# A change to a kernel

A Trainium2 kernel in raw Bass. Each change is traced through the code before it is run; then its result is given, and at the end why.

## The inputs

From the reference program:

~~~python
kernel_name = 'mk_vit_tower_d1_tok_img2048_r4_6f97e8'
~~~

The reference program's inputs, by name, type and shape:

~~~text
x: float32 [16, 256, 64, 2]
L0_tok_log_dt: float32 [256]
L0_tok_B_ri: float32 [256, 64, 2]
L0_tok_inv_A_real: float32 [256, 64]
L0_tok_A_imag: float32 [256, 64]
L0_attn_wq: float32 [512, 512]
L0_attn_wk: float32 [512, 512]
L0_attn_wv: float32 [512, 512]
L0_attn_wo: float32 [512, 512]
L0_ffn_router_w: float32 [32, 512]
L0_ffn_e_bias: float32 [32]
L0_ffn_W_gate: float32 [32, 512, 256]
L0_ffn_W_up: float32 [32, 512, 256]
L0_ffn_W_down: float32 [32, 256, 512]
L0_ffn_shared_gate: float32 [512, 512]
L0_ffn_shared_up: float32 [512, 512]
L0_ffn_shared_down: float32 [512, 512]
~~~

## The kernel

This version passes the check below. Parts that the changes do not touch are left out, as marked.

~~~python
import numpy as np
import concourse.bass as bass
from concourse import mybir
from contextlib import ExitStack
F32 = mybir.dt.float32
BF16 = mybir.dt.bfloat16
F32R = mybir.dt.float32r
I32 = mybir.dt.int32
U32 = mybir.dt.uint32
ALU = mybir.AluOpType
ACT = mybir.ActivationFunctionType
AX = mybir.AxisListType
P = 128
NB, S, D = 16, 256, 512
T = NB * S
NT = T // P
# ... lines 17 to 21 left out
START = 4
# ... lines 23 to 28 left out
def start(eng, made):
    for s in made:
        eng.sem_inc(s, START)
class Chain:
    def __init__(self, eng, sem):
        self.eng, self.sem, self.base, self.n = eng, sem, 0, 0
# ... lines 35 to 37 left out
    def wait(self):
        self.eng.wait_ge(self.sem, self.base + self.n + START)
# ... lines 40 to 42 left out
    def enter(self, i, per):
        self.outer, self.per = self.base + self.n, per
        self.base, self.n = self.outer + i * per, 0
    def leave(self, trips):
        assert self.n == self.per, (self.n, self.per)
        self.base, self.n = self.outer + self.per * trips, 0
def state_space(nc, c_in, params, h_dram):
    with ExitStack() as ctx:
        sb = lambda name, shape, dt=F32: ctx.enter_context(nc.sbuf_tensor(name, shape, dt))
# ... lines 52 to 76 left out
        def _(sp):
            start(sp, made)
            sp.dma_start(prm[:, :, :], params[:, :, :]).then_inc(prm_in, 16)
            with sp.Fori(0, NCHUNK // 2) as i:
                for u in range(2):
                    sp.wait_ge(c_free[u], i + START)
                    sp.dma_start(cin[:, u], c_in[:, bass.ds(i * (2 * JG) + u * JG, JG), :, :]).then_inc(c_loaded[u], 16)
        @block.scalar
        def _(act):
# ... lines 86 to 88 left out
            with act.Fori(0, NCHUNK // 2) as i:
                for u in range(2):
# ... lines 91 to 96 left out
                    for h2 in range(2):
                        for a in range(NHI):
                            p0 = h2 * 64 + a * NB
                            j0 = i * (2 * JG) + u * JG
                            dst = h_dram.rearrange("(c j e) d -> e c j d", c=NB, e=2)[
                                h2, :, bass.ds(j0, JG), a * LO:(a + 1) * LO]
# ... lines 103 to 106 left out
        def _(dve):
# ... lines 108 to 163 left out
            with dve.Fori(0, NCHUNK // 2) as i:
                ch.enter(i, 2 * 39)
                for u in range(2):
                    js = bass.ds(i * (2 * JG) + u * JG, JG)
# ... lines 168 to 174 left out
                    dve.sem_inc(c_free[u], 1)
# ... lines 176 to 181 left out
                    dve.sem_inc(qw_ready[u], 1)
                ch.leave(NCHUNK // 2)
        @block.tensor
        def _(pe):
            with pe.Fori(0, NCHUNK // 2) as i:
                for u in range(2):
                    pe.wait_ge(qw_ready[u], i + 1 + START)
                    pe.wait_ge(kout_ready[u], i * 4 + START)
                    pe.sem_inc(pe_turns, 1)
# ... lines 191 to 203 left out
def layernorm_stats(nc, ctx, name):
    sb = lambda n, shape: ctx.enter_context(nc.sbuf_tensor(name + n, shape, F32))
    return sb("_stat", [P, NT, 6]), sb("_mv", [P, NT, 2]), sb("_rstd", [P, NT])
def attention(nc, res, h_dram, wqkvo, rope_tab, ident_in, identb_in, mask_in, headmask_in):
    with ExitStack() as ctx:
        sb = lambda name, shape, dt=F32: ctx.enter_context(nc.sbuf_tensor(name, shape, dt))
# ... lines 210 to 267 left out
        def turns(eng, body, enter=None, leave=None):
            body(Turn("first", -1))
            with eng.Fori(0, LOOP) as i:
                if enter:
                    enter(i)
                body(Turn("loop", i))
# ... lines 274 to 287 left out
        def _(pool):
            def body(t):
                if t.projects():
# ... lines 291 to 295 left out
                    pool.sem_inc(pool_pace, 1)
# ... lines 297 to 344 left out
        def _(dve):
# ... lines 346 to 351 left out
            for k in range(NT):
# ... lines 353 to 356 left out
            for k in range(NT):
                ch.did(v.bn_aggr(mv[:, k, :], stat[:, k, :]))
            ch.wait()
            dve.sem_inc(rstd_ready, 1)
# ... lines 361 to 363 left out
            dve.sem_inc(setup, 1)
            def body(t):
                G = lambda g: t.b * NG + g
                B1 = t.b + 1
                for g in range(NG):
                    if t.attends():
# ... lines 370 to 375 left out
                        if g == 0:
                            for u in range(2):
                                n, before = t.pj(f"O{u}")
                                dve.wait_ge(pj_full[n], before + 1 + START)
                                slot = res[:, bass.ds(t.b * 2 + u, 1), :] if t.kind == "loop" else res[:, t.b * 2 + u:t.b * 2 + u + 1, :]
                                v.tensor_tensor(slot, pj[n][:, :].unsqueeze(1), slot, ALU.add).then_inc(pj_free[n], 1)
                    if g == 0 and t.projects():
                        for u in range(2):
                            k = B1 * 2 + u
                            at = (lambda a: a[:, bass.ds(k, 1)]) if t.kind == "loop" else (lambda a: a[:, k:k + 1])
                            src = res[:, bass.ds(k + 2, 1), :] if t.kind == "loop" else res[:, k + 2:k + 3, :]
# ... lines 387 to 424 left out
            with dve.Fori(0, LOOP) as i:
                ch.enter(i, NG * (3 + 1) + 4 * 3)
                body(Turn("loop", i))
# ... lines 428 to 498 left out
                            last = nc.tensor.transpose(pta[:, h, :], p0[:, h, :], ident[:])
                        last.then_inc(pta_full, 1)
                        pe.wait_ge(p_ready, G(g) * 2 + 2 + START)
                        pe.wait_ge(ptb_free, G(g) + START)
                        for h in range(GH):
                            last = nc.tensor.transpose(ptb[:, h, :], p1[:, h, 0:P], ident[:])
                        last.then_inc(ptb_full, 1)
                        pe.wait_ge(pta_free, G(g) * 2 + 1 + START)
                        for h in range(GH):
                            last = nc.tensor.transpose(pta[:, h, :], p1[:, h, P:S], ident[:])
                        last.then_inc(pta_full, 1)
                        if g == 0:
                            pe.wait_ge(vcur_ready, t.b + 1 + START)
                        pe.wait_ge(ptb_free, G(g) + 1 + START)
                        pe.wait_ge(oT_ready, G(g) + START)
                        for k in range(2):
                            if k == 1:
                                pe.wait_ge(pta_free, G(g) * 2 + 2 + START)
                            for h in range(GH):
                                rows = slice(32 * h, 32 * h + 32)
                                head = slice((g * GH + h) * DH, (g * GH + h + 1) * DH)
                                src = pt1[:, h, :] if k else pt0[:, h, :]
                                cols = slice(P, S) if k else slice(0, S)
                                mm(od[rows, 0, cols], vcur[:, k, head], src, start=(k == 0), stop=(k == 1), skip_group_check=True)
                                last = mm(od[rows, 1, cols], ones[:], src, start=False, stop=(k == 1), skip_group_check=True)
                        last.then_inc(od_full, 1)
            turns(pe, body)
            pe.wait_ge(oT_ready, NB * NG + START)
            n, before = Turn("last", NB - 1).pj("O0")
            for u in range(2):
                pe.wait_ge(pj_free[u], before + 1 + START)
                out_proj(u, u)
NE, NGRP, GE = 32, 8, 4
TOPG, TOPK = 3, 4
CAP = -(-5 * T // (4 * NE))
HALF = CAP // 2
DI = 256
ROUTE_SCALE = 2.5
PER_BLOCK = 82
FAR = 1 << 20
def feed_forward(nc, res, rw_in, bias_in, ident_in, tri_in, ones_in, iota_in, shared_w, xn_dram, table, out):
    TQ = 4
    TB = TQ * P
    NBLK = T // TB
    with ExitStack() as ctx:
        sb = lambda name, shape, dt=F32: ctx.enter_context(nc.sbuf_tensor(name, shape, dt))
        sem, made = semaphores(nc, ctx)
        rw = sb("rw", [P, NG, NE])
        rwh = sb("rwh", [P, NG, NE], F32R)
        rwl = sb("rwl", [P, NG, NE], F32R)
        bias = sb("bias", [P, NE])
        ident = sb("ident2", [P, P])
        tri = sb("tri", [P, P], BF16)
        ones = sb("ones2", [P, P], BF16)
        iota = sb("iota", [P, 3, NE])
        w = sb("w_shared", [P, 3, NG, D])
        wh = sb("wh_shared", [P, 3, NG, D], F32R)
        wl = sb("wl_shared", [P, 3, NG, D], F32R)
        stat, mv = sb("stat2", [P, TQ, 6]), sb("mv2", [P, TQ, 2])
        vare, half, rstd = sb("vare2", [P, TQ]), sb("half2", [P, TQ]), sb("rstd2", [P, TQ])
        xn = sb("xn2", [P, TQ, D])
        xh = sb("xh2", [P, NG, TB], F32R)
        xl = sb("xl2", [P, NG, TB], F32R)
        lgT = sb("lgT", [NE, TB])
        score = sb("score", [P, TQ, NE])
        sc = sb("sc", [P, TQ, NE])
        ga = sb("ga", [P, 4, TQ * NGRP])
        gs = sb("gs", [P, TQ, NGRP])
        gpick = sb("gpick", [P, 2, TQ, NGRP])
        gmask = sb("gmask", [P, TQ, NGRP])
        gcand = sb("gcand", [P, TQ, NGRP])
        best = sb("best", [P, 2, TQ])
        cand = sb("cand", [P, 2, TQ, NE])
        oh = sb("oh", [P, TOPK, TQ, NE])
        picked = sb("picked", [P, TQ, TOPK, NE])
        chosenb = sb("chosenb", [P, TQ, NE], BF16)
        place = sb("place", [P, TQ, NE])
        carry = sb("carry", [P, NE])
        wsel = sb("wsel", [P, TQ, TOPK])
        wsum = sb("wsum", [P, TQ])
# ... lines 579 to 585 stand in the diff
        hh = sb("hh", [P, NG, TB], F32R)
        hl = sb("hl", [P, NG, TB], F32R)
        ys = sb("ys", [P, 2, D])
        bank = lambda name, shape: ctx.enter_context(nc.psum_tensor(name, shape, F32))
        tp = [bank("tp0", [P, TB]), bank("tp1", [P, TB])]
        pg = [bank(f"pg{u}", [P, TB]) for u in range(2)]
        pu = [bank(f"pu{u}", [P, TB]) for u in range(2)]
        py = [bank(f"py{u}", [P, D]) for u in range(2)]
        two = lambda name: [sem(f"{name}{u}") for u in range(2)]
        small_in, w_in, w_split, chain = sem("small_in"), [sem(f"w_in{k}") for k in range(3)], sem("w_split"), sem("ffn_dve")
        wh_done, pool_set, empty_out = sem("wh_done"), sem("pool_set"), sem("empty_out")
        mv_ready, rstd_ready, xn_ready, xn_stored = sem("mv_ready"), sem("rstd_ready"), sem("xn2_ready"), sem("xn2_stored")
        tp_full, tp_free, xh_ready = two("tp_full"), two("tp_free"), sem("xh_ready")
        lgT_ready, score_ready, chosen_ready = sem("lgT_ready"), sem("score_ready"), sem("chosen_ready")
        gu_full, sg_ready, h_ready, hf_ready, hh_ready = two("gu_full"), two("sg_ready"), sem("h_ready"), two("hf_ready"), sem("hh_ready")
        py_full, py_free, ys_free = two("py_full"), two("py_free"), two("ys_free")
        slots_ready, scattered, out_stored = sem("slots_ready"), sem("scattered"), sem("out_stored")
        pace_p, pace_a = sem("ffn_pool_pace"), sem("ffn_act_pace")
        slots_out = ctx.enter_context(nc.semaphore("slots_out"))
        block = ctx.enter_context(nc.Block())
        def turns(eng, body, enter=None, leave=None):
            body("first", -1)
            with eng.Fori(0, NBLK - 1) as i:
                if enter:
                    enter(i)
                body("loop", i)
                if leave:
                    leave()
# ... lines 614 to 622 stand in the diff
            for dst, src in ((ident, ident_in), (rw, rw_in), (bias, bias_in), (tri, tri_in), (ones, ones_in), (iota, iota_in)):
                sp.dma_start(dst[:], src[:]).then_inc(small_in, 16)
            for k in range(3):
                sp.dma_start(w[:, k], shared_w[:, k]).then_inc(w_in[k], 16)
            sp.wait_ge(pool_set, 2 + START)
            sp.dma_start(table.rearrange("(p s) c -> p (s c)", p=P), empty[:]).then_inc(empty_out, 16)
            xrows = xn_dram.rearrange("(t p) d -> p t d", p=P)
            rows = out.rearrange("(t p) d -> p t d", p=P)
            def body(kind, n):
                if kind != "last":
                    sp.wait_ge(xn_ready, (n + 1) * TQ + TQ + START)
                    dst = xrows[:, bass.ds(n * TQ + TQ, TQ), :] if kind == "loop" else xrows[:, 0:TQ, :]
                    sp.dma_start(dst, xn[:]).then_inc(xn_stored, 16)
                if kind != "first":
                    for u in range(2):
                        sp.wait_ge(ys_free[u], n * 2 + 2 + START)
                    at = bass.ds(n * TQ, TQ) if kind == "loop" else slice(n * TQ, n * TQ + TQ)
                    src = bass.ds(n * TQ + 2, TQ) if kind == "loop" else slice(n * TQ + 2, n * TQ + 2 + TQ)
                    sp.dma_start(rows[:, at, :], res[:, src, :]).then_inc(out_stored, 16)
            turns(sp, body)
            sp.wait_ge(xn_stored, 16 * NBLK + START)
            sp.wait_ge(out_stored, 16 * NBLK + START)
            sp.wait_ge(empty_out, 16 + START)
        @block.gpsimd
        def _(pool):
            g = nc.gpsimd
            ev = empty[:].rearrange("p (s c) -> p s c", c=2)
# ... lines 650 to 689 stand in the diff
            mm = nc.tensor.matmul
            def exact(dst, terms):
                parts = [(a[x], b[y]) for a, b in terms for x, y in ((0, 0), (0, 1), (1, 0))]
                for m, (a, b) in enumerate(parts):
                    last = mm(dst, a, b, start=(m == 0), stop=(m == len(parts) - 1))
                return last
            def prepare(n):
                pe.wait_ge(xn_ready, n * TQ + TQ + START)
                for c in range(NG):
                    b, before = tp_use(f"x{c}", n)
                    pe.wait_ge(tp_free[b], before + START)
                    for q in range(TQ):
                        last = nc.tensor.transpose(tp[b][:, q * P:(q + 1) * P], xn[:, q, c * P:(c + 1) * P], ident[:])
                    last.then_inc(tp_full[b], 1)
            def logits(n):
                b, before = tp_use("lg", n)
                pe.wait_ge(tp_free[b], before + START)
                pe.wait_ge(tp_free[1], tp_use("x3", n)[1] + 1 + START)
                exact(tp[b][0:NE, :], [((rwh[:, c, :], rwl[:, c, :]), (xh[:, c, :], xl[:, c, :])) for c in range(NG)]
                      ).then_inc(tp_full[b], 1)
            def scores(n):
                b, before = tp_use("lt", n)
                pe.wait_ge(tp_free[b], before + START)
                pe.wait_ge(lgT_ready, n + 1 + START)
                for q in range(TQ):
                    last = nc.tensor.transpose(tp[b][:, q * NE:(q + 1) * NE], lgT[:, q * P:(q + 1) * P], ident[0:NE, 0:NE])
                last.then_inc(tp_full[b], 1)
            def count(n):
                b, before = tp_use("count", n)
                pe.wait_ge(chosen_ready, n + 1 + START)
                pe.wait_ge(tp_free[b], before + START)
                cnt = tp[b][:, 0:(TQ + 1) * NE].rearrange("p (q e) -> p q e", e=NE)
                for q in range(TQ):
                    mm(cnt[:, TQ, :], ones[:], chosenb[:, q, :], start=(q == 0), stop=(q == TQ - 1))
                mm(cnt[:, 0:TQ, :], tri[:], chosenb[:], start=True, stop=False, skip_group_check=True)
                for q in range(TQ - 1):
                    src = chosenb[:, q:q + 1, :].to_broadcast([P, TQ - 1 - q, NE])
                    last = mm(cnt[:, q + 1:TQ, :], ones[:], src, start=False, stop=(q == TQ - 2), skip_group_check=True)
                last.then_inc(tp_full[b], 1)
            def body(kind, n):
                if kind == "first":
                    prepare(0)
                    pe.wait_ge(w_split, 1 + START)
                    logits(0)
                    scores(0)
                    return
                for f in range(NG):
                    u = f % 2
                    pe.wait_ge(hf_ready[u], n * 2 + f // 2 + START)
                    if kind == "loop" and f == 0 or kind == "last":
                        pe.wait_ge(w_split, 4 + START)
                    for dst, k in ((pg, 0), (pu, 1)):
                        cols = slice(f * P, (f + 1) * P)
# ... lines 743 to 760 stand in the diff
            pe.wait_ge(small_in, 96 + START)
            turns(pe, body)
        @block.scalar
        def _(act):
            A = nc.scalar.activation
            act.wait_ge(small_in, 96 + START)
            A(rwh[:], rw[:], ACT.Copy).then_inc(wh_done, 1)
            def split_high(k):
                act.wait_ge(w_in[k], 16 + START)
                A(wh[:, k], w[:, k], ACT.Copy).then_inc(wh_done, 1)
            def prepare(n):
                for c in range(NG):
# ... lines 773 to 784 stand in the diff
                act.wait_ge(score_ready, n + 1 + START)
                act.sem_inc(tp_free[b], 1)
            def body(kind, n):
                if kind == "first":
# ... lines 789 to 794 stand in the diff
                    u = f % 2
                    act.wait_ge(hf_ready[u], n * 2 + f // 2 + START)
                    act.wait_ge(gu_full[u], n * 2 + (f // 2 + 1) + START)
                    A(sg[:, u], pg[u][:], ACT.Silu).then_inc(sg_ready[u], 1)
                    act.wait_ge(hf_ready[u], n * 2 + (f // 2 + 1) + START)
# ... lines 800 to 810 stand in the diff
        @block.vector
        def _(dve):
            v = nc.vector
            ch = Chain(dve, chain)
            TT = lambda o, a, b, op: ch.did(v.tensor_tensor(o, a, b, op))
            along = lambda a, m: a.unsqueeze(2).to_broadcast([P, TQ, m])
            row = lambda k, m: iota[:, k:k + 1, 0:m].to_broadcast([P, TQ, m])
            def statistics(kind, n):
                for q in range(TQ):
                    at = bass.ds(n * TQ + (TQ + q + 2), 1) if kind == "loop" else slice(q + 2, q + 3)
                    ch.did(v.bn_stats(stat[:, q, :], res[:, at, :]))
                ch.wait()
                for q in range(TQ):
                    ch.did(v.bn_aggr(mv[:, q, :], stat[:, q, :]))
                ch.wait()
                v.tensor_scalar(vare[:], mv[:, :, 1], 1e-5, None, ALU.add).then_inc(mv_ready, 1)
            def normalise(kind, n):
                dve.wait_ge(xn_stored, (n + 1) * 16 + START)
                dve.wait_ge(tp_full[1], tp_use("x3", n)[1] + 1 + START) if kind == "loop" else None
                dve.wait_ge(rstd_ready, n + 2 + START)
                for q in range(TQ):
                    at = bass.ds(n * TQ + (TQ + q + 2), 1) if kind == "loop" else slice(q + 2, q + 3)
                    v.tensor_scalar(xn[:, q:q + 1, :], res[:, at, :], mv[:, q, 0:1], rstd[:, q:q + 1],
                                    ALU.subtract, ALU.mult).then_inc(xn_ready, 1)
            def lower_x(n):
                for c in range(NG):
                    b, before = tp_use(f"x{c}", n)
                    dve.wait_ge(xh_ready, n * NG + (c + 1) + START)
                    v.tensor_tensor(xl[:, c, :], tp[b][:], xh[:, c, :].bitcast(F32), ALU.subtract).then_inc(tp_free[b], 1)
            def first_best(cand_, best_, pick, values, k, m):
                ch.step(v.tensor_reduce(best_, values, AX.X, ALU.max))
                ch.step(v.tensor_tensor(cand_, values, along(best_, m), ALU.is_equal))
                ch.step(v.tensor_tensor(cand_, cand_, row(k, m), ALU.mult))
                ch.step(v.tensor_reduce(best_, cand_, AX.X, ALU.min))
                ch.step(v.tensor_tensor(pick, row(k, m), along(best_, m), ALU.is_equal))
            four = sc[:].rearrange("p t (g m) -> p (t g) m", m=GE)
            def pick_groups(n):
                dve.wait_ge(score_ready, n + 1 + START)
                ch.step(v.tensor_tensor(sc[:], score[:], bias[:, :].unsqueeze(1).to_broadcast([P, TQ, NE]), ALU.add))
                TT(ga[:, 0], four[:, :, 0], four[:, :, 1], ALU.max)
                TT(ga[:, 1], four[:, :, 2], four[:, :, 3], ALU.max)
                TT(ga[:, 2], four[:, :, 0], four[:, :, 1], ALU.add)
                TT(ga[:, 3], four[:, :, 2], four[:, :, 3], ALU.add)
                ch.wait()
                gsf = gs[:].rearrange("p t g -> p (t g)")
                TT(gsf, ga[:, 0], ga[:, 1], ALU.add)
                TT(ga[:, 2], ga[:, 2], ga[:, 3], ALU.max)
                ch.wait()
                ch.step(v.tensor_tensor(gsf, gsf, ga[:, 2], ALU.max))
                for k in range(TOPG):
                    pick = gpick[:, k % 2] if k else gmask[:]
                    first_best(gcand[:], best[:, k % 2], pick, gs[:], 1, NGRP)
                    ch.did(v.scalar_tensor_tensor(gs[:], pick, -1e30, gs[:], ALU.mult, ALU.add))
                    if k:
                        TT(gmask[:], gmask[:], pick, ALU.add)
                    ch.wait()
                ch.step(v.tensor_tensor(four, four, gmask[:].rearrange("p t g -> p (t g)").unsqueeze(2).to_broadcast(
                    [P, TQ * NGRP, GE]), ALU.mult))
            def pick_expert(k):
                ch.wait()
                first_best(cand[:, k % 2], best[:, k % 2], oh[:, k], sc[:], 0, NE)
                ch.did(v.scalar_tensor_tensor(sc[:], oh[:, k], -1e30, sc[:], ALU.mult, ALU.add))
                TT(picked[:, :, k, :], oh[:, k], score[:], ALU.mult)
            def weigh(n):
                ch.wait()
                TT(cand[:, 0], oh[:, 0], oh[:, 1], ALU.add)
                TT(cand[:, 1], oh[:, 2], oh[:, 3], ALU.add)
                ch.wait()
                ch.did(v.tensor_reduce(wsel[:], picked[:], AX.X, ALU.add))
                v.tensor_tensor(chosenb[:], cand[:, 0], cand[:, 1], ALU.add).then_inc(chosen_ready, 1)
                ch.wait()
# ... lines 882 to 888 stand in the diff
                b, before = tp_use("count", n)
                dve.wait_ge(tp_full[b], before + 1 + START)
                cnt = tp[b][:, 0:(TQ + 1) * NE].rearrange("p (q e) -> p q e", e=NE)
                ch.step(v.tensor_tensor(place[:], cnt[:, 0:TQ], carry[:].unsqueeze(1).to_broadcast([P, TQ, NE]), ALU.add))
                v.tensor_tensor(carry[:], cnt[:, TQ], carry[:], ALU.add).then_inc(tp_free[b], 1)
                ch.did(v.tensor_scalar(cand[:, 0], place[:], float(CAP), float(FAR), ALU.is_ge, ALU.mult))
                ch.step(v.tensor_tensor(place[:], place[:], row(2, NE), ALU.add))
                ch.step(v.tensor_tensor(place[:], place[:], cand[:, 0], ALU.add))
                for k in range(TOPK):
                    TT(picked[:, :, k, :], oh[:, k], place[:], ALU.mult)
                ch.wait()
                ch.step(v.tensor_reduce(slotf[:], picked[:], AX.X, ALU.add))
                v.tensor_copy(slots[:], slotf[:]).then_inc(slots_ready, 1)
            def hidden(n, f):
                u = f % 2
                dve.wait_ge(sg_ready[u], n * 2 + (f // 2 + 1) + START)
                v.tensor_tensor(hf[:, u], pu[u][:], sg[:, u], ALU.mult).then_inc(hf_ready[u], 1)
            def lower_h(n, f):
                dve.wait_ge(hh_ready, n * NG + (f + 1) + START)
                v.tensor_tensor(hl[:, f], hf[:, f % 2], hh[:, f].bitcast(F32), ALU.subtract).then_inc(h_ready, 1)
            def body(kind, n):
                if kind == "first":
                    statistics(kind, n)
                    normalise(kind, n)
                    dve.wait_ge(small_in, 96 + START)
                    dve.wait_ge(wh_done, 1 + START)
                    v.tensor_tensor(rwl[:], rw[:], rwh[:].bitcast(F32), ALU.subtract).then_inc(w_split, 1)
                    lower_x(0)
                    for k in range(3):
                        dve.wait_ge(wh_done, k + 2 + START)
                        v.tensor_tensor(wl[:, k], w[:, k], wh[:, k].bitcast(F32), ALU.subtract).then_inc(w_split, 1)
                    return
                hidden(n, 0)
                if kind == "loop":
                    statistics(kind, n)
# ... lines 924 to 944 stand in the diff
                ch.enter(i, PER_BLOCK)
                body("loop", i)
                ch.leave(NBLK - 1)
            body("last", NBLK - 1)
def experts(nc, gate_in, up_in, down_in, ident_in, xn_dram, table, out):
    NI = DI // P
    R = 4
    with ExitStack() as ctx:
        sb = lambda name, shape, dt=F32: ctx.enter_context(nc.sbuf_tensor(name, shape, dt))
        sem, made = semaphores(nc, ctx)
        ident = sb("ident4", [P, P])
        wg = sb("wg", [P, R, NG, DI])
        wu = sb("wu", [P, R, NG, DI])
        wd = sb("wd", [P, R, NI, D])
        wdh = sb("wdh", [P, 2, NI, D], F32R)
        wdl = sb("wdl", [P, 2, NI, D], F32R)
        tab = sb("tab", [2 * NE, HALF, 2])
        tokens = sb("tokens", [HALF, 2 * NE], I32)
        weight = sb("weight", [HALF, 2 * NE])
        xtok = sb("xtok", [HALF, R, 2], I32)
        ytok = sb("ytok", [HALF, R, 2], I32)
        xg = sb("xg", [HALF, R, 2, D])
        xT = sb("xTe", [P, 2, NG, CAP])
        sg = sb("sge", [P, 2, NI, CAP])
        hf = sb("hfe", [P, 2, NI, CAP])
        hh = sb("hhe", [P, 2, NI, CAP], F32R)
        hl = sb("hle", [P, 2, NI, CAP], F32R)
        y = sb("y", [HALF, R, 2, D])
        bank = lambda name, shape: ctx.enter_context(nc.psum_tensor(name, shape, F32))
        px = [bank(f"px{k}", [P, 2, CAP]) for k in range(2)]
        pg = [bank(f"peg{k}", [P, NI, CAP]) for k in range(2)]
        pu = [bank(f"peu{k}", [P, NI, CAP]) for k in range(2)]
        py = [bank(f"pey{k}", [P, D]) for k in range(2)]
        ident_loaded, cleared = sem("ident_loaded"), sem("cleared")
        tab_loaded, tab_turned, tab_ready = sem("tab_loaded"), sem("tab_turned"), sem("tab_ready")
        gu_loaded, d_loaded = [[sem(f"{name}{k}") for k in range(R)] for name in ("gu_loaded", "d_loaded")]
        x_full, xT_ready, gu_full, sg_ready = sem("x_full"), sem("xT_ready"), sem("egu_full"), sem("esg_ready")
        hf_ready, hh_ready, h_ready = sem("ehf_ready"), sem("ehh_ready"), sem("eh_ready")
        wdh_ready, wd_ready = sem("wdh_ready"), sem("wd_ready")
        y_full, y_ready, y_done = sem("ey_full"), sem("ey_ready"), sem("ey_done")
        x_loaded, y_added = [[ctx.enter_context(nc.semaphore(f"{name}{k}")) for k in range(R)]
                             for name in ("x_loaded", "y_added")]
        xpicked, ypicked = sem("xpicked"), sem("ypicked")
        pace = sem("expert_pace")
        block = ctx.enter_context(nc.Block())
        class Expert:
            def __init__(self, i, c):
                self.i, self.c, self.n = i, c, i * R + c
                self.slot, self.turn = c % R, i + c // R
                self.half = c % 2
            def ahead(self, k):
                return Expert(self.i, self.c + k)
            def columns(self):
                return bass.ds(self.i * (2 * R) + 2 * self.c, 2)
        def each(eng, body, first, last):
            turns = (last - first) // R
            with eng.Fori(0, turns) as i:
                for k in range(R):
                    body(Expert(i, first + k))
            for c in range(first + turns * R, last):
                body(Expert(0, c))
        @block.sync
        def _(sp):
            start(sp, made)
            sp.dma_start(tab[:], table.rearrange("(g s) c -> g s c", s=HALF)).then_inc(tab_loaded, 16)
            sp.dma_start(ident[:], ident_in[:]).then_inc(ident_loaded, 16)
            def load(e):
                k, at = e.slot, bass.ds(e.n, 1)
                sp.wait_ge(gu_full, e.n - R + 1 + START)
                sp.dma_start(wg[:, k:k + 1], gate_in[:, at]).then_inc(gu_loaded[k], 16)
                sp.dma_start(wu[:, k:k + 1], up_in[:, at]).then_inc(gu_loaded[k], 16)
                sp.wait_ge(wd_ready, e.n - R + 1 + START)
                sp.dma_start(wd[:, k:k + 1], down_in[:, at]).then_inc(d_loaded[k], 16)
            each(sp, load, 0, NE)
        @block.gpsimd
        def _(pool):
            g = nc.gpsimd
            pool.wait_ge(cleared, 1 + START)
            pool.wait_ge(tab_ready, 2 + START)
            def gather(e):
                k = e.slot
                pool.wait_ge(x_full, e.n - R + 1 + START)
                pool.sem_inc(pace, 1)
                g.tensor_copy(xtok[:, k], tokens[:, e.columns()]).then_inc(xpicked, 1)
                pool.wait_ge(xpicked, e.n + 1 + START)
                pool.sem_inc(pace, 1)
                for h in range(2):
                    g.indirect_dma_start(xg[:, k, h, :], None, xn_dram[:, :],
                                         bass.IndirectOffsetOnAxis(xtok[:, k, h:h + 1].bitcast(U32), 0),
                                         bounds_check=T - 1, oob_is_err=False).then_inc(x_loaded[k], 16)
            def add(e, first=False):
                k = e.slot
                if not first:
                    last = e.ahead(-1)
                    pool.wait_ge(y_added[last.slot], last.turn * 32 + 32)
                    pool.sem_inc(y_done, 1)
                pool.wait_ge(y_ready, e.n + 1 + START)
                pool.sem_inc(pace, 1)
                g.tensor_copy(ytok[:, k], tokens[:, e.columns()]).then_inc(ypicked, 1)
                pool.wait_ge(ypicked, e.n + 1 + START)
                pool.sem_inc(pace, 1)
                for h in range(2):
                    g.indirect_dma_start(out[:, :], bass.IndirectOffsetOnAxis(ytok[:, k, h:h + 1].bitcast(U32), 0),
                                         y[:, k, h, :], None, bounds_check=T - 1, oob_is_err=False,
# ... lines 1049 to 1112 left out
        def _(act):
# ... lines 1114 to 1124 left out
            def scale(e):
                act.wait_ge(y_done, e.n - R + 1 + START)
                act.wait_ge(y_full, e.n + 1 + START)
                act.sem_inc(pace, 1)
                for h in range(2):
                    last = A(y[:, e.slot, h, :], py[h][0:HALF, :], ACT.Copy,
                             scale=weight[:, bass.ds(e.i * (2 * R) + (2 * e.c + h), 1)])
# ... lines 1132 to 1168 left out
def build(nc, c_in, params, wqkvo, rope_tab, ident_in, identb_in, mask_in, headmask_in, rw_in, bias_in,
# ... lines 1170 to 1172 left out
    table = nc.dram_tensor("slot_table", (NE * CAP, 2), F32, kind="Internal").ap()
    state_space(nc, c_in, params, h_dram)
    with ExitStack() as ctx:
        sb = lambda name, shape, dt=F32: ctx.enter_context(nc.sbuf_tensor(name, shape, dt))
        res = sb("res", [P, 2 + NT, D])
        attention(nc, res, h_dram, wqkvo, rope_tab, ident_in, identb_in, mask_in, headmask_in)
        feed_forward(nc, res, rw_in, bias_in, ident_in, tri_in, ones_in, iota_in, shared_w, xn_dram, table, out)
    experts(nc, gate_in, up_in, down_in, ident_in, xn_dram, table, out)
def kernel(x, L0_tok_log_dt, L0_tok_B_ri, L0_tok_inv_A_real, L0_tok_A_imag, L0_attn_wq, L0_attn_wk, L0_attn_wv,
# ... lines 1182 to 1214 left out
    iota = np.broadcast_to(np.stack([e - NE, e - NGRP, e * CAP]), (P, 3, NE))
    ins = {
        "c_in": c_in, "params": params, "wqkvo": wqkvo, "rope": rope, "ident": ident, "identb": ident.astype(bf),
        "mask": mask, "headmask": headmask, "rw": rw, "ebias": ebias, "tri": tri, "ones": np.ones((P, P), bf),
        "iota": iota, "shared_w": shared_w, "gate": experts_lay(L0_ffn_W_gate), "up": experts_lay(L0_ffn_W_up),
# ... lines 1220 to 1231 left out
~~~

## The check

Each version is built for the chip and then run in the instruction-level simulator with its race detector on. The run must end, and the outputs must be finite and agree with the reference within bounds. A version can fail by a data race, a semaphore race, a deadlock, NaN or inf, wrong values, a read of memory that it has not written, or a refusal by the build. The simulator fills memory that was never written with NaN and refuses most reads of bytes that still belong to an earlier tile.

## Change 1, to the kernel above

~~~diff
--- before.py
+++ after.py
@@ -579,7 +579,7 @@
         slotf = sb("slotf", [P, TQ, TOPK])
         slots = sb("slots", [P, TQ, TOPK], I32)
         tw = sb("tw", [P, TQ, TOPK, 2])
-        tok = sb("tok", [P, NT], I32)
+        tok = sb("tok", [P, NT + TQ], I32)
         empty = sb("empty", [P, 2 * NE * CAP // P])
         sg = sb("sg", [P, 2, TB])
         hf = sb("hf", [P, 2, TB])
@@ -614,9 +614,11 @@
             body("last", NBLK - 1)
         def tp_use(name, n):
             if name == "count":
-                return 0, n * 4 + 3
+                return 0, n * 4 + (3 if isinstance(n, int) else 6)
             k = ["x0", "x1", "x2", "x3", "lg", "lt"].index(name)
-            return k % 2, (n * 4 if k % 2 == 0 else n * 3) + k // 2
+            if k % 2:
+                return 1, n * 3 + k // 2
+            return 0, k // 2 if isinstance(n, int) else n * 4 + (k // 2 - 1)
         @block.sync
         def _(sp):
             start(sp, made)
@@ -650,40 +652,40 @@
             g.memset(ev[:, :, 0], float(FAR)).then_inc(pool_set, 1)
             g.memset(ev[:, :, 1], 0.0).then_inc(pool_set, 1)
             g.memset(half[:], -0.5).then_inc(pool_set, 1)
-            g.iota(tok[:], [[P, NT]], base=0, channel_multiplier=1).then_inc(pool_set, 1)
-            pool.wait_ge(pool_set, 4 + START)
+            g.memset(slots[:], FAR).then_inc(pool_set, 1)
+            g.memset(tw[:], 0.0).then_inc(pool_set, 1)
+            g.iota(tok[:], [[P, NT + TQ]], base=-TB, channel_multiplier=1).then_inc(pool_set, 1)
+            pool.wait_ge(pool_set, 6 + START)
+            def scatter(kind, n, tks, before):
+                pool.wait_ge(slots_ready, n + 1 + START)
+                if kind == "loop":
+                    pool.sem_inc(pace_p, 1)
+                for k in range(TOPK):
+                    g.tensor_copy(tw[:, :, k, 0], tks).then_inc(pool_set, 1)
+                pool.wait_ge(pool_set, 6 + TOPK + before * TOPK + START)
+                pool.wait_ge(empty_out, 16 + START)
+                for q in range(TQ):
+                    for k in range(TOPK):
+                        g.indirect_dma_start(
+                            table[:, :], bass.IndirectOffsetOnAxis(slots[:, q, k:k + 1].bitcast(U32), 0),
+                            tw[:, q, k, :], None, bounds_check=NE * CAP - 1, oob_is_err=False).then_inc(slots_out, 16)
+                pool.wait_ge(slots_out, before * (16 * TQ * TOPK) + 16 * TQ * TOPK)
+                pool.sem_inc(scattered, 1)
             def body(kind, n):
                 if kind != "last":
                     pool.wait_ge(mv_ready, n + 2 + START)
                     pool.sem_inc(pace_p, 1)
                     g.tensor_tensor(rstd[:], vare[:], half[:], ALU.pow).then_inc(rstd_ready, 1)
                 if kind != "first":
+                    scatter(kind, n - 1, tok[:, bass.ds(n * TQ, TQ)] if kind == "loop" else tok[:, n * TQ:n * TQ + TQ], n)
                     for q in range(TQ):
                         u = q % 2
                         pool.wait_ge(py_free[u], n * 2 + (q // 2 + 1) + START)
                         pool.sem_inc(pace_p, 1)
                         at = bass.ds(n * TQ + (q + 2), 1) if kind == "loop" else slice(n * TQ + q + 2, n * TQ + q + 3)
                         g.tensor_tensor(res[:, at, :], ys[:, u:u + 1, :], res[:, at, :], ALU.add).then_inc(ys_free[u], 1)
-                    pool.wait_ge(slots_ready, n + 1 + START)
-                    if n is NBLK - 1 or kind == "loop":
-                        pool.sem_inc(pace_p, 1)
-                    tks = tok[:, bass.ds(n * TQ, TQ)] if kind == "loop" else tok[:, n * TQ:n * TQ + TQ]
-                    for k in range(TOPK):
-                        g.tensor_copy(tw[:, :, k, 0], tks).then_inc(pool_set, 1)
-                    pool.wait_ge(pool_set, 4 + TOPK + n * TOPK + START)
-                    if kind == "loop":
-                        pool.sem_inc(pace_p, 1)
-                    else:
-                        pool.wait_ge(empty_out, 16 + START)
-                    if kind == "loop":
-                        pool.wait_ge(empty_out, 16 + START)
-                    for q in range(TQ):
-                        for k in range(TOPK):
-                            g.indirect_dma_start(
-                                table[:, :], bass.IndirectOffsetOnAxis(slots[:, q, k:k + 1].bitcast(U32), 0),
-                                tw[:, q, k, :], None, bounds_check=NE * CAP - 1, oob_is_err=False).then_inc(slots_out, 16)
-                    pool.wait_ge(slots_out, n * (16 * TQ * TOPK) + 16 * TQ * TOPK)
-                    pool.sem_inc(scattered, 1)
+                if kind == "last":
+                    scatter(kind, n, tok[:, NT:NT + TQ], NBLK)
             turns(pool, body)
         @block.tensor
         def _(pe):
@@ -743,18 +745,18 @@
                         last = exact(dst[u][:], [((wh[:, k, c, cols], wl[:, k, c, cols]), (xh[:, c, :], xl[:, c, :]))
                                                  for c in range(NG)])
                     last.then_inc(gu_full[u], 1)
+                if kind == "loop":
+                    prepare(n + 1)
                 pe.wait_ge(h_ready, n * NG + NG + START)
                 for q in range(TQ):
                     u = q % 2
-                    if q == 1:
+                    if q == 3:
                         count(n)
-                        if kind == "loop":
-                            prepare(n + 1)
                     pe.wait_ge(py_free[u], n * 2 + q // 2 + START)
                     cols = slice(q * P, (q + 1) * P)
                     exact(py[u][:], [((hh[:, f, cols], hl[:, f, cols]), (wh[:, 2, f, :], wl[:, 2, f, :])) for f in range(NG)]
                           ).then_inc(py_full[u], 1)
-                    if kind == "loop" and q == 2:
+                    if kind == "loop" and q == 1:
                         logits(n + 1)
                 if kind == "loop":
                     scores(n + 1)
@@ -773,12 +775,13 @@
                     b, before = tp_use(f"x{c}", n)
                     act.wait_ge(tp_full[b], before + 1 + START)
                     A(xh[:, c, :], tp[b][:], ACT.Copy).then_inc(xh_ready, 1)
-            def scores(n):
+            def logits(n):
                 b, before = tp_use("lg", n)
                 act.wait_ge(tp_full[b], before + 1 + START)
                 A(lgT[:], tp[b][0:NE, :], ACT.Copy).then_inc(lgT_ready, 1)
                 act.wait_ge(lgT_ready, n + 1 + START)
                 act.sem_inc(tp_free[b], 1)
+            def scores(n):
                 b, before = tp_use("lt", n)
                 act.wait_ge(tp_full[b], before + 1 + START)
                 A(score[:].rearrange("p q e -> p (q e)"), tp[b][:, 0:TQ * NE], ACT.Sigmoid).then_inc(score_ready, 1)
@@ -789,6 +792,7 @@
                     prepare(0)
                     for k in range(3):
                         split_high(k)
+                    logits(0)
                     scores(0)
                     return
                 for f in range(NG):
@@ -800,11 +804,13 @@
                     A(hh[:, f], hf[:, u], ACT.Copy).then_inc(hh_ready, 1)
                 for q in range(TQ):
                     u = q % 2
-                    if q == 1 and kind == "loop":
+                    if q == 0 and kind == "loop":
                         prepare(n + 1)
                     act.wait_ge(ys_free[u], n * 2 + q // 2 + START)
                     act.wait_ge(py_full[u], n * 2 + (q // 2 + 1) + START)
                     A(ys[:, u], py[u][:], ACT.Copy).then_inc(py_free[u], 1)
+                    if q == 1 and kind == "loop":
+                        logits(n + 1)
                 if kind == "loop":
                     scores(n + 1)
             turns(act, body)
@@ -882,7 +888,7 @@
                 ch.step(v.tensor_reduce(wsum[:], wsel[:], AX.X, ALU.add))
                 ch.step(v.tensor_scalar(wsum[:], wsum[:], 1e-20, None, ALU.add))
                 ch.step(v.reciprocal(wsum[:], wsum[:]))
-                dve.wait_ge(scattered, n + START)
+                dve.wait_ge(scattered, n + 1 + START)
                 ch.step(v.tensor_tensor(wsel[:], wsel[:], wsum[:].unsqueeze(2).to_broadcast([P, TQ, TOPK]), ALU.mult))
                 ch.did(v.tensor_scalar(tw[:, :, :, 1], wsel[:], ROUTE_SCALE, None, ALU.mult))
             def give_slots(n):
@@ -924,21 +930,21 @@
                 pick_groups(n)
                 lower_h(n, 0)
                 hidden(n, 1)
+                if kind == "loop":
+                    normalise(kind, n)
                 pick_expert(0)
-                pick_expert(1)
                 lower_h(n, 1)
                 hidden(n, 2)
-                if kind == "loop":
-                    normalise(kind, n)
+                pick_expert(1)
                 pick_expert(2)
-                pick_expert(3)
                 lower_h(n, 2)
                 hidden(n, 3)
-                weigh(n)
                 lower_h(n, 3)
-                give_slots(n)
                 if kind == "loop":
                     lower_x(n + 1)
+                pick_expert(3)
+                weigh(n)
+                give_slots(n)
             ch.did(v.memset(carry[:], 0.0))
             body("first", -1)
             with dve.Fori(0, NBLK - 1) as i:
~~~

### Trace

1. The hunks, in order.
 - `tok` grows from NT to NT + TQ int32 columns.
 - `tp_use` gets new counts for bank tp0 (x0, x2, lg, count). Bank tp1 keeps `n*3 + k//2`.
 - Pool adds memsets of `slots` and `tw`, and shifts the iota base by -TB. `scatter` becomes a function that runs one block late, plus once more in "last".
 - PE runs `prepare(n+1)` before the py loop, `logits(n+1)` after q=1 and `count(n)` before q=3.
 - ACT splits `logits` from `scores`, with `prepare` at q=0 and `logits` after q=1.
 - DVE waits for `scattered` at n+1 instead of n.
 - The DVE body moves `normalise`, `pick_expert`, `lower_h` and `lower_x`.

2. Space. The feed_forward tensors and `res` add up per partition as follows. `res` is 69632, the three weight tensors 73728, `xn` 8192, `xh`/`xl` 16384, `hh`/`hl` 16384, `sg`/`hf` 8192, `ys` 4096 and `lgT` 2048. The smaller ones add about 12256. The old total is about 210912 bytes, and 16 more give 210928. The Trainium skill's SBUF page leaves about 208 KiB, or 212992 bytes. It still fits.

3. Do the tp0 counts match the new issue order? T = 4096 and TB = 512, so NBLK = 8 and the loop runs i = 0..6. "first" issues x0, x2, lg, and the int branch gives 0, 1, 2. Loop i=0 issues x0(1), x2(1), lg(1), count(0). The formulas give 4-1=3, 4, 5, and `n*4 + 6` = 6. At i=1 they give 7, 8, 9, 10. At i=6 they give 27, 28, 29, 30. "last" has int n=7, and count gives 28+3 = 31; earlier uses are 3 + 28 = 31. In the loop `n` and `n+1` are register expressions, so the non-int branch is taken. The counts are exact.

4. Bank tp1: x1, x3, lt use 3n, 3n+1, 3n+2. PE still issues x1, x3, then lt in `scores(n+1)`, so these counts hold.

5. Can tp0 be overwritten while read? x2(1) waits for 4 releases, which includes `lower_x` on x0. lg(1) waits for 5 and also for x3's release. count(0) waits for 6, ACT's release after its `lgT_ready` wait. x0(2) waits for 7, DVE's release on the `carry` op. DVE and ACT increments are separated by PE's waits and `tp_full`, so none can stand in for another. ACT and DVE do not read one bank together, because DVE waits for `xh_ready`. Nothing is left unordered in tp0.

6. Does `normalise`, now earlier, overwrite `xn` in use? It waits for `xn_stored` (n+1)*16, the store of block n, and for `tp_full[1]` at x3 of block n, the last transpose reading the old `xn`. SP issued that store before its `ys_free` waits. `rstd_ready` n+2 comes from Pool's first operation in turn n, after `mv_ready` n+2 from `statistics`. The overwrite is ordered.

7. `xh` and `xl`: ACT writes `xh` only after `tp_full` of x0(n+1), which PE issues after all gate/up matmuls of block n. The Trainium skill's tensor engine page says matmuls complete in program order. `xl` follows `xh_ready`. The old readers are finished.

8. Does the new order close a cycle? Loop n=0.
 - PE finishes gate/up f=3, which needs hidden 0 and 1. `prepare(1)` needs `xn_ready` from `normalise`, placed right after hidden(0,1).
 - x2 waits for `lower_x` of x0. DVE reaches it after lower_h(0,3), which needs only ACT's f=3 copy, before ACT's `prepare`.
 - PE then gets `h_ready` 4, runs q=0 and q=1, and logits; ACT does q=0, q=1, and logits.
 - PE q=2 needs `py_free[0]` from ACT q=0. count(0) needs `chosen_ready` 1, from `weigh` before its `scattered` wait.
 - `scattered` 1 needs Pool's dummy scatter, which waits for `slots_ready` 0 and `empty_out`. `empty_out` needs `pool_set` 2, already given.
 - give_slots gets `tp_full[0]` 7 and frees. PE runs q=3 and scores(1), and ACT follows.
 A middle turn n=3 adds `scatter` of block 2, whose `slots_ready` 3 was given in DVE's previous turn. Pool's adds for the prior block need only PE and ACT work of that turn. In "last", Pool scatters block 6, adds, then waits for `slots_ready` 8; DVE's weigh(7) needs `scattered` 8, which is 7 loop turns plus the first scatter of "last". No cycle appears.

9. Late scatter values. `tok[p,c] = -512 + p + 128c`. Block n-1 uses columns 4n..4n+3, giving 128(4(n-1)+q)+p. The final one takes columns 32..35, giving 128(28+q)+p, as needed. The dummy at n=0 has `slots` = 1<<20, above the bound 32*160-1 = 5119, with `oob_is_err=False`, so its negative tokens land nowhere. Even a float bit pattern in `slots` would exceed the bound.

10. Is `tw` read unwritten by the dummy? `g.memset(tw[:], 0.0)` covers both columns, and `pool_set` 6 is awaited. Counts: `pool_set` needs 10 at n=0, 38 at the first scatter of "last", 42 at the second, with six setup increments and four per scatter. `slots_out` needs 256, then 2048, then 2304. All agree.

11. `tw` and `slots` reuse: DVE writes `tw[...,1]` of block n after `scattered` n+1, which Pool gives after all scatters of block n-1 reach full count. `slots` is written later still. The Pool memsets precede that same signal. Pool's next scatter waits for `slots_ready`, after the chain wait that covers `tw`. This closes both directions.

12. The dropped `pace_p` increments: nobody is printed waiting on `pace_p`. The `pool_set`, `empty_out` and `slots_ready` waits all remain, so no ordering is lost. Whether the builder needs a pace there is not shown.

13. `score` and `lgT`. ACT's next Sigmoid waits for lt, which PE issues after count(n), which waited for `chosen_ready`. The `ch.wait()` opening `weigh` covers the last `picked` reads of `score`. `lgT` is rewritten only after the former lt transpose was awaited. Both are safe.

14. DVE order. The chain operations per turn are unchanged, so 82 stands. lower_h(n,3) directly after hidden(n,3) still waits for `hh_ready`, which follows from `hf_ready`. give_slots now follows `weigh` directly; its write to `cand[:, 0]` follows `tp_full` of count, hence the chosenb read. `carry` is carried over through `tp_free[0]`, PE and `tp_full[0]`. No read-after-write is exposed.

15. Forecast: the riskiest new access is the dummy and delayed scatter reading `slots` and `tw` beside DVE's rewrites. `dve.wait_ge(scattered, n + 1 + START)` closes it, with the two memsets. The remaining doubt is the builder's treatment of the removed paces. A pass is expected.

Verdict before the run: it passes the check (chance of passing: 88 in 100).

### Result

The version passed the check.

## Why change 1 passed

A near version deadlocked:

~~~text
DeadlockException: Deadlock detected!
simulate(): machine quiescent with 42 timeline(s) still parked — deadlock:
  core 0 I-2391: parked on SemWait { wait: SyncWait { sync_type: semaphore, id: 171, ant_name: Some("py_free1"), wait_mode: sem_ge_reg, wait_value: None, wait_reg: Some("Pool_tmp_2377") }, receive_overhead_ns: 8 }
  core 0 I-2791: parked on SemWait { wait: SyncWait { sync_type: semaphore, id: 154, ant_name: Some("tp_free0"), wait_mode: sem_ge_reg, wait_value: None, wait_reg: Some("PE_tmp_2788") }, receive_overhead_ns: 29 }
~~~

From that version to this one:

~~~diff
--- before.py
+++ after.py
@@ -776,5 +776,5 @@
                     act.wait_ge(tp_full[b], before + 1 + START)
                     A(xh[:, c, :], tp[b][:], ACT.Copy).then_inc(xh_ready, 1)
-            def scores(n):
+            def logits(n):
                 b, before = tp_use("lg", n)
                 act.wait_ge(tp_full[b], before + 1 + START)
@@ -782,4 +782,5 @@
                 act.wait_ge(lgT_ready, n + 1 + START)
                 act.sem_inc(tp_free[b], 1)
+            def scores(n):
                 b, before = tp_use("lt", n)
                 act.wait_ge(tp_full[b], before + 1 + START)
@@ -792,4 +793,5 @@
                     for k in range(3):
                         split_high(k)
+                    logits(0)
                     scores(0)
                     return
@@ -808,4 +810,6 @@
                     act.wait_ge(py_full[u], n * 2 + (q // 2 + 1) + START)
                     A(ys[:, u], py[u][:], ACT.Copy).then_inc(py_free[u], 1)
+                    if q == 1 and kind == "loop":
+                        logits(n + 1)
                 if kind == "loop":
                     scores(n + 1)
~~~

The fragile place is PSUM bank tp0. PE now runs `count(n)` before the q=3 product, and `count` waits for `tp_free[b]` at `n * 4 + 6` uses. At loop n=0 those six are x0, x2, lg of block 0 and x0, x2, lg of block 1. The sixth release is ACT's `act.sem_inc(tp_free[b], 1)` after copying lg(1) to `lgT`.

In this version ACT does that in `if q == 1 and kind == "loop": logits(n + 1)`. From PE's work of that turn, the point needs only the gate and up matmuls, the transposes of `prepare(n + 1)`, the q=0 and q=1 products and the lg matmuls, all issued before `count`.

The near version kept the lg copy inside `scores(n + 1)`, after ACT's q=3 copy. ACT's q=3 copy needs `py_full[1]` a second time. PE issues that product only after `count(0)`, which waits for the sixth release while only five exist.

The message fits: I-2791 is a PE wait on `tp_free0`, and I-2391 a Pool wait on `py_free1`, which ACT's q=3 copy would raise. It prints no values, so the turn n=0 is likely, from the count. The rule comes from the code: an in-order engine must not place a release behind work that waits for it. The simulator pass does not settle a run on the chip (not run).

The trace in hindsight. The forecast was right. Steps 5 and 8 decide it together: step 5 has "count(0) waits for 6, ACT's release after its `lgT_ready` wait", and step 8 puts ACT's q=0, q=1 and logits before count(0). Step 8 itself names only `chosen_ready` for count.

One sentence of step 8 is false: "Pool's adds for the prior block need only PE and ACT work of that turn". In turn n the adds are for block n, and they also depend on DVE: the products follow `h_ready`, and q=3 follows `count(n)`, which waits for `chosen_ready`. No cycle results, since `chosen_ready` is raised before the `scattered` wait.

Step 15 names the scatter as riskiest; the near run points to tp0. The doubt in steps 12 and 15 about dropped paces is settled for this build and simulator.

To carry over. When a change moves a consumer of a shared PSUM bank on one engine, list every release its wait counts, and check that no other engine has one of them queued behind work that the moved consumer precedes.
